# A change to a kernel

A Trainium2 kernel in raw Bass. Each change is traced through the code before it is run; then its result is given, and at the end why.

## The inputs

From the reference program:

~~~python
kernel_name = 'mk_gnn_ffn_d1_gnn_r8_256db6'
~~~

The reference program's inputs, by name, type and shape:

~~~text
x: float32 [2500, 256]
src: int32 [80000]
dst: int32 [80000]
L0_gnn_W: float32 [4, 256, 64]
L0_gnn_a_src: float32 [4, 64]
L0_gnn_a_dst: float32 [4, 64]
L0_ffn_gamma: float32 [256]
L0_ffn_beta: float32 [256]
L0_ffn_Wr: float32 [256, 8]
L0_ffn_br: float32 [8]
L0_ffn_W1: float32 [8, 256, 512]
L0_ffn_b1: float32 [8, 512]
L0_ffn_W2: float32 [8, 512, 256]
L0_ffn_b2: float32 [8, 256]
~~~

## The kernel

This version passes the check below. Parts that the changes do not touch are left out, as marked.

~~~python
import concourse.bass as bass
from concourse import mybir
from contextlib import ExitStack
class Chain:
    def __init__(self, eng, sem):
        self.eng, self.sem, self.done, self.trip, self.per_trip, self.base = eng, sem, 0, 0, 0, 0
    def link(self, ins):
        self.done += 1
        ins.then_inc(self.sem, 1)
        self.eng.wait_ge(self.sem, self.done + self.trip * self.per_trip)
    def enter(self, trip, per_trip):
        self.trip, self.per_trip, self.base = trip, per_trip, self.done
    def leave(self, trips):
        assert self.done - self.base == self.per_trip, (self.done - self.base, self.per_trip)
        self.done = self.base + trips * self.per_trip
        self.trip, self.per_trip = 0, 0
def gat_moe_kernel(nc, x, src, dst, gnn_w, a_src, a_dst, gamma, beta, wr, br, w1, b1, w2, b2, out):
    fp32, bf16, i32 = mybir.dt.float32, mybir.dt.bfloat16, mybir.dt.int32
    ALU = mybir.AluOpType
    ACT = mybir.ActivationFunctionType
    AX = mybir.AxisListType
    P = 128
    N, F = x.shape
    H, _, FO = gnn_w.shape
    HF = H * FO
    KF = F // P
    E = src.shape[0]
    TPR = 5
    RL = TPR * P
    Q = E // RL
    assert Q * RL == E and Q <= P
    NB = (N + P - 1) // P
    LASTB = N - (NB - 1) * P
    CHUNKS = E // P
    G = (CHUNKS + 2 * NB - 1) // 2
    NT = 2 * G
    PH = 32
    NPH = (NT + PH - 1) // PH
    TG = (NPH * PH + P - 1) // P
    TABT = TG * P
    RING = 128
    AHEAD = 80
    SUB = P // PH
    KINDS = 3
    BT = 8
    GB = BT // 2
    NBAT = NT // BT
    PB = PH // BT
    assert NT % BT == 0 and CHUNKS * P == E and RING % PH == 0 and H * PH == P
    MW = HF + H
    NE, _, HID = w1.shape
    FC = HID // P
    BS = P
    TOP = 2
    NBLK = (TOP * N + NE * (BS - 1)) // BS
    EG = (N + BS - 1) // BS
    BIG = 1e38
    EPS = 1e-5
    h_tab = nc.dram_tensor("h_tab", (NB * P, MW), fp32).ap()
    ed_tab = nc.dram_tensor("ed_tab", (TABT * P + NB * P, H), fp32).ap()
    ed_parts = ed_tab[0:TABT * P, :].rearrange("(t i r) h -> i t (r h)", i=SUB, r=PH)
    ds_tab = nc.dram_tensor("ds_tab", (CHUNKS, 2 * P), i32).ap()
    rs_tab = nc.dram_tensor("rs_tab", (TABT, P), fp32).ap()
    chain_tab = nc.dram_tensor("chain_tab", (2, 1 + TABT * SUB), fp32).ap()
    z_tab = nc.dram_tensor("z_tab", (NB * P, F), fp32).ap()
    ys_tab = nc.dram_tensor("ys_tab", (TOP * NB * P + NBLK * BS, F), fp32).ap()
    NH = NBLK
# ... lines 68 to 71 left out
    with ctx:
        def sb(name, shape, dt=fp32):
            return ctx.enter_context(nc.sbuf_tensor(name, shape, dt))
        def sem(name):
            return ctx.enter_context(nc.semaphore(name))
        psum = ctx.enter_context(nc.psum_tensor("psum", [P, 8, 512], fp32))
        bank = [psum[:, i, :] for i in range(8)]
# ... lines 79 to 81 left out
        def early(width, dt=fp32):
            a = ring_flat[:, used[0]:used[0] + width]
            used[0] += width
            return a if dt == fp32 else a.bitcast(dt)
# ... lines 86 to 135 left out
        TB = sb("TB", [P, 2, P])
# ... lines 137 to 139 left out
        OHB = 4
# ... lines 141 to 144 left out
        acc_flat = acc[:, :, :].rearrange("p b w -> p (b w)")
        ident = sb("ident", [P, P])
        ones = sb("ones", [P, P])
        iota_f = sb("iota_f", [P, P])
# ... lines 149 to 151 left out
        KH = KINDS * H
        at_links = [0]
        def link_row(width, rows_=PH):
            a = links[0:rows_, at_links[0]:at_links[0] + width]
            at_links[0] += width
            return a
# ... lines 158 to 172 left out
        NCOL = NE * FC + 2 * KF
        col_rows = edB_flat[0:NCOL, at + NE:at + NE + P]
        col_T = edB_flat[:, at + NE + P:at + NE + P + NCOL]
        b1_T = col_T[:, 0:NE * FC]
        wr_g, wr_b = (edB_flat[:, at + NE + n * KF * NE:at + NE + (n + 1) * KF * NE]
                      .rearrange("p (k e) -> p k e", k=KF) for n in range(2))
        wr_sum, wr_off = (edB_flat[:, at + NE + 2 * KF * NE + n * NE:at + NE + 2 * KF * NE + (n + 1) * NE]
                          for n in range(2))
        assert (2 * KF + 2) * NE <= P
        gamma_col, beta_col = col_T[:, NE * FC:NE * FC + KF], col_T[:, NE * FC + KF:NCOL]
        at += NE + P + NCOL
        assert at <= 192
# ... lines 185 to 198 left out
        n_blk, n_incl, n_excl = late(NE), late(NE), late(NE)
        assert (NPH - 1) * PH % RING == 0 and used[0] <= PH * MW
        used[0] = PH * MW
        x_again_flat = late(NB * F)
        x_again = x_again_flat.rearrange("p (b f) -> p b f", b=NB)
        y_at = used[0]
        w1_all = late(NE * KF * HID).rearrange("p (e w) -> p e w", e=NE)
        FREED = (RING - PH) * MW
        assert used[0] <= FREED
        W2_FIRST = (FREED - used[0]) // (FC * F)
        w2_all = late(NE * FC * F).rearrange("p (e c f) -> p e c f", e=NE, c=FC)
        raw_off = late(NB * NE).rearrange("p (b e) -> p b e", e=NE)
        gran = late(EG)
        n_cmp = late(NE * EG).rearrange("p (e g) -> p e g", e=NE)
        blk_cmp = late(NBLK * (NE - 1)).rearrange("p (j e) -> p j e", j=NBLK)
        blk_f = late(NBLK)
        blk_e = late(NBLK, i32)[0:1, :]
        PAIRS = TOP * NB
        pos_i, lane_i, col_i = (late(PAIRS, i32) for _ in range(3))
        lane_f = late(PAIRS // 2, bf16)
        col_f, lane32 = late(PAIRS), late(PAIRS)
        pair_f = late(PAIRS)
        iota_b = late(P // 2, bf16)
        CH = 10
        assert PAIRS % CH == 0
        col_eq = late(2 * CH * NH // 2, bf16).rearrange("p (u i c) -> p u i c", u=2, i=CH)
        who_b, who_t, node_f, spare = late(NH), late(NH), late(NH), late(NH)
        node_ix, dest_ix = late(NH, i32), late(NH, i32)
        parts = [0]
        def over_x(width):
            a = x_again_flat[:, parts[0]:parts[0] + width]
            parts[0] += width
            assert parts[0] <= NB * F
            return a
        XB = 8
        YB = 4
        xs_in = over_x(XB * F).rearrange("p (u f) -> p u f", u=XB)
        xsT = over_x(2 * KF * BS).rearrange("p (u k n) -> p u k n", u=2, k=KF)
        h_rows = over_x(2 * HID).rearrange("p (u h) -> p u h", u=2)
        hT = exA_flat[:, 0:2 * FC * BS]\
            .rearrange("p (u c n) -> p u c n", u=2, c=FC)
        y_out = shared[:, 0:YB * F].rearrange("p (u f) -> p u f", u=YB)
        OUT_PARTS = ((0, 2), (2, 6), (6, 10), (10, 14), (14, 17), (17, NB))
        ON_PE = (1, 5, 9, 12, 13, 16, 17)
        y_two = ring_flat[:, y_at:y_at + TOP * NB * F].rearrange("p (b k f) -> p b k f", b=NB, k=TOP)
        assert TOP * NB <= 2 * NE * KF * FC // 2 and y_at + TOP * NB * F <= RING * MW
        w_diag = shared[:, YB * F:YB * F + 2 * len(ON_PE) * P].rearrange("p (n k m) -> p n k m", k=TOP, m=P)
        lane_oh = shared[:, 0:PAIRS * P // 2].bitcast(bf16).rearrange("p (i n) -> p i n", i=PAIRS)
        col_oh = exA_flat[:, 0:PAIRS * NH].bitcast(bf16).rearrange("p (i s c) -> p i s c", i=PAIRS, s=2)
        assert used[0] <= RING * MW, used
        s_const, s_pool, s_dve = sem("s_const"), sem("s_pool"), sem("s_dve")
        x_in, w_in, a_in, ends_in = (sem(n) for n in ("x_in", "w_in", "a_in", "ends_in"))
        pads_set, bigs_set, ed_filled = sem("pads_set"), sem("bigs_set"), sem("ed_filled")
        row_diag, row_ends = sem("row_diag"), sem("row_ends")
        here_in, next_in = sem("here_in"), sem("next_in")
        step_made, passed_made, selected = sem("step_made"), sem("passed_made"), sem("selected")
        qb_ready, half_ready, counted, ds_put = (sem(n) for n in ("qb_ready", "half_ready", "counted", "ds_put"))
        q_copied = sem("q_copied")
        brow_in, S_diag, S_done = sem("brow_in"), sem("S_diag"), sem("S_done")
        chunks_ready, lay_in = sem("chunks_ready"), sem("lay_in")
        lay_ready, lay_T, lay_copied = sem("lay_ready"), sem("lay_T"), sem("lay_copied")
        cols_T, row_made, rows_in = sem("cols_T"), sem("row_made"), sem("rows_in")
        rs_stored, rs_in = sem("rs_stored"), sem("rs_in")
        var_ready, std_ready = sem("var_ready"), sem("std_ready")
        X_SETS = ((0, NB),)
        wext_ready = sem("wext_ready")
        xn_ready, xT_done, xT_copied, h_done, h_copied = (
            sem(n) for n in ("xn_ready", "xT_done", "xT_copied", "h_done", "h_copied"))
        h_stored = [sem(f"h_stored{u}") for u in range(2)]
        e_copied = sem("e_copied")
        start_ready, next_done, spos_ready = sem("start_ready"), sem("next_done"), sem("spos_ready")
        ed_put = sem("ed_put")
        X_in = [sem(f"X_in{u}") for u in range(2)]
        early_over, acc_zeroed = sem("early_over"), sem("acc_zeroed")
        flags_made, chain_put, rows_read, rs_laid, seeds_laid = (
            sem(n) for n in ("flags_made", "chain_put", "rows_read", "rs_laid", "seeds_laid"))
        chain_in = [sem(f"chain_in{u}") for u in range(2)]
        gates_made, turned_w, fac_used, fac_in = (sem(n) for n in ("gates_made", "turned_w", "fac_used", "fac_in"))
        gathered = [sem(f"gathered{u}") for u in range(RING // PH)]
        gap_made, fac_made, oh_row_ready, b2_in = (
            sem(n) for n in ("gap_made", "fac_made", "oh_row_ready", "b2_in"))
        z_ready, ex_ready = sem("z_ready"), sem("ex_ready")
        squared, oh_made = sem("squared"), sem("oh_made")
        weighed, batch_done, flushed = sem("weighed"), sem("batch_done"), sem("flushed")
        soft = bank[6]
        sums = [bank[i] for i in range(6)]
        exP = bank[7][:, 0:2 * P].rearrange("p (u e) -> p u e", u=2)
        NSUM = len(sums)
        consts_in, b1_T_done, b1_T_ready = sem("consts_in"), sem("b1_T_done"), sem("b1_T_ready")
        wrg_ready, sums_done, router_ready = (sem(n) for n in ("wrg_ready", "sums_done", "router_ready"))
        norm_ready, normed = sem("norm_ready"), sem("normed")
        SETS = ((0, 4), (4, 12), (12, NB))
        X1_SETS = ((0, 2), (2, 6), (6, 12), (12, NB))
        assert NB % 2 == 0 and SETS[-1][0] < NB - 1
        x_again_in = [sem(f"x_again_in{n}") for n in range(len(SETS))]
        lanes_known, lane_squared, lanes_made = (sem(n) for n in ("lanes_known", "lane_squared", "lanes_made"))
        z_stored, table_in, table_done, where_ready = (
            sem(n) for n in ("z_stored", "table_in", "table_done", "where_ready"))
        xT1_done, xT1_copied, logits_done = (
            sem(n) for n in ("xT1_done", "xT1_copied", "logits_done"))
        gap_ready, gap_exp, mask_ready, ranks_done, pos_ready = (
            sem(n) for n in ("gap_ready", "gap_exp", "mask_ready", "ranks_done", "pos_ready"))
        x1_made, w1_in, w2_in = (sem(n) for n in ("x1_made", "w1_in", "w2_in"))
        xs_got = [sem(f"xs_got{u}") for u in range(XB)]
        xsT_done, xsT_copied, l1_done, gelu_done, l2_done, y_ready = (
            sem(n) for n in ("xsT_done", "xsT_copied", "l1_done", "gelu_done", "l2_done", "y_ready"))
        rows_copied, hT_done = sem("rows_copied"), sem("hT_done")
        y_put = [sem(f"y_put{u}") for u in range(YB)]
        y_in = [sem(f"y_in{n}") for n in range(len(OUT_PARTS))]
        weights_ready, diag_made, summed, summed_copied = (
            sem(n) for n in ("weights_ready", "diag_made", "summed", "summed_copied"))
        combined = sem("combined")
        s_out = sem("s_out")
        block = ctx.enter_context(nc.Block())
        def numbers(engine, table, first, count, lo, hi):
            return nc.values_load_multi_w_load_instructions(
                table[0:1, first:first + count], engines=[engine], min_val=lo, max_val=hi,
                skip_runtime_bounds_check_because="counts of a path that is bounded by its construction")[1]
        NCONST = 9
        FEW = 4
        SUMS_AT = 3
        ROOT_AT = 16
        BR = 32
        assert NB + 1 <= BR
        SPREAD = Q // 16 * 16
        LAST16 = LASTB // 16 * 16
        CHUNKS16 = CHUNKS // 16 * 16
        assert 0 < LAST16 < LASTB and 0 < CHUNKS16 < CHUNKS
        LAYOUT_AT = (6, 7, 8)
        def load_results(queue, n):
            lo, hi = OUT_PARTS[n]
            whole, last = min(hi, NB - 1), (NB - 1) * P
            queue.dma_start(y_two[:, lo:whole, :, :].rearrange("p b k f -> p b (k f)"),
                            ys_tab[TOP * lo * P:TOP * whole * P, :].rearrange("(b p k) f -> p b (k f)", p=P, k=TOP))\
                 .then_inc(y_in[n], 16)
            if hi == NB:
                for a, b in ((0, LAST16), (LAST16, LASTB)):
                    queue.dma_start(y_two[a:b, NB - 1, :, :].rearrange("p k f -> p (k f)"),
                                    ys_tab[TOP * (last + a):TOP * (last + b), :].rearrange("(p k) f -> p (k f)", k=TOP))\
                         .then_inc(y_in[n], 16)
        @block.sync
        def _(sp):
            with nc.allow_non_contiguous_dma(reason="one element a row"):
# ... lines 342 to 383 left out
            def load_chain(f):
                if f >= 2:
                    sp.wait_ge(gates_made, f - 1)
                first = f * PH * SUB
                sp.dma_start(goes[f % 2][:, 0:P], chain_tab[0, first:first + P].partition_broadcast(PH))\
                  .then_inc(chain_in[f % 2], 16)
                sp.dma_start(goes[f % 2][:, P:2 * P + 1], chain_tab[1, first:first + P + 1].partition_broadcast(PH))\
                  .then_inc(chain_in[f % 2], 16)
            def load_X(f):
                if f >= 2:
                    sp.wait_ge(seeds_laid, f - 1)
                for i in range(SUB):
                    sp.dma_start(X[i * PH:(i + 1) * PH, f % 2, :], ed_parts[i, f * PH:(f + 1) * PH, :])\
                      .then_inc(X_in[f % 2], 16)
# ... lines 398 to 402 left out
            load_X(1)
            b1_n = NE * FC
            for to, frm in ((br_bc, br.partition_broadcast(P)),
                            (wr_sb, wr.rearrange("(k p) e -> p k e", p=P)),
# ... lines 407 to 413 left out
            def rows_of(table, first, lo, hi):
                return table[first + lo * P:first + hi * P, :].rearrange("(b p) f -> p b f", p=P)
            def load_w2(e):
                sp.dma_start(w2_all[:, e, :, :], w2[e, :, :].rearrange("(c p) f -> p c f", p=P))\
                  .then_inc(w2_in, 16)
# ... lines 419 to 424 left out
            for e in range(NE):
                sp.dma_start(w1_all[:, e, :].rearrange("p (k h) -> p k h", k=KF),
                             w1[e, :, :].rearrange("(k p) h -> p k h", p=P)).then_inc(w1_in, 16)
            for e in range(W2_FIRST):
                load_w2(e)
# ... lines 430 to 438 left out
            for u in range(YB):
                sp.wait_ge(y_put[u], 16 * ((NBLK - u + YB - 1) // YB))
            for n in range(len(OUT_PARTS)):
                load_results(sp, n)
# ... lines 443 to 450 left out
        def _(pool):
            for m in (ident, shift, corner):
                pool.memset(m[:, :], 0.0).then_inc(s_pool, 1)
            pool.memset(ones[:, :], 1.0).then_inc(s_const, 1)
            pool.wait_ge(s_pool, 3)
            for m, base, mult, width in ((ident, 0, 1, P), (shift, -1, 1, P), (corner, P - 1, P, P)):
                pool.affine_select(out=m[:, :], in_=m[:, :], compare_op=ALU.not_equal, fill=1.0,
                                   base=base, pattern=[[-1, width]], channel_multiplier=mult)\
# ... lines 459 to 464 left out
            pool.indirect_dma_start(
                out=brow[0:BR, :], out_offset=None, in_=dst_rows,
                in_offset=bass.IndirectOffsetOnAxis(ap=qbi[0:BR, 0:1], axis=0)).then_inc(brow_in, 16)
            pool.wait_ge(chunks_ready, 1)
            pool.wait_ge(ds_put, 64)
            for g in range(TG):
                pool.indirect_dma_start(
                    out=lay[:, g, :], out_offset=None, in_=ds_tab,
                    in_offset=bass.IndirectOffsetOnAxis(ap=chunk_i[:, g:g + 1], axis=0)).then_inc(lay_in, 16)
            pool.wait_ge(spos_ready, 1)
            pool.wait_ge(ed_filled, 16 * H)
            for b in range(NB):
                if b % 2 == 0:
                    pool.wait_ge(e_copied, b // 2 + 1)
                pool.indirect_dma_start(
                    out=ed_tab, out_offset=bass.IndirectOffsetOnAxis(ap=spos[:, b:b + 1], axis=0),
                    in_=e_node[:, b, H:2 * H], in_offset=None).then_inc(ed_put, 16)
            pool.wait_ge(h_stored[0], 16 * ((NB // 2 + 1) // 2))
# ... lines 483 to 488 left out
            for t in range(NT):
                if t % BT == 0 and t >= AHEAD:
                    pool.wait_ge(batch_done, (t - AHEAD) // BT + 1)
                pool.indirect_dma_start(
                    out=ring[:, t % RING, :], out_offset=None, in_=h_tab,
                    in_offset=bass.IndirectOffsetOnAxis(ap=srcP[:, t:t + 1], axis=0))\
                    .then_inc(gathered[t // PH % len(gathered)], 16)
            def fetch_slots(j):
                u = j % XB
                if j >= XB:
                    pool.wait_ge(xsT_done, j - XB + 1)
                pool.indirect_dma_start(
                    out=xs_in[:, u, :], out_offset=None, in_=z_tab,
                    in_offset=bass.IndirectOffsetOnAxis(ap=node_ix[:, j:j + 1], axis=0)).then_inc(xs_got[u], 16)
            def put_slots(j):
                pool.wait_ge(y_ready, j + 1)
                pool.indirect_dma_start(
                    out=ys_tab, out_offset=bass.IndirectOffsetOnAxis(ap=dest_ix[:, j:j + 1], axis=0),
                    in_=y_out[:, j % YB, :], in_offset=None).then_inc(y_put[j % YB], 16)
            pool.wait_ge(where_ready, 1)
# ... lines 509 to 511 left out
            pool.wait_ge(where_ready, 2)
            for j in range(NBLK):
                if j and j + XB - 1 < NBLK:
                    fetch_slots(j + XB - 1)
                put_slots(j)
        @block.tensor
        def _(pe):
# ... lines 519 to 522 left out
            def select(b):
                u = 2 * (b % 3)
                pe.wait_ge(passed_made, 1 if b < FEW else 2)
                if b >= 3:
                    pe.wait_ge(counted, b - 2)
                    pe.wait_ge(q_copied, b - 2)
                half = RL // 2
                pe.matmul(bank[u][:, 0:half], passed[0:Q, b, :], row_step[0:Q, 0:half], start=True, stop=True)
                pe.matmul(bank[u + 1][:, 0:half + 1], passed[0:Q, b, :], row_step[0:Q, half:RL + 1],
                          start=True, stop=True).then_inc(selected, 1)
# ... lines 533 to 541 left out
            def transposes(i):
                pe.wait_ge(xn_ready, 2 * i + 2)
                if i >= 2:
                    pe.wait_ge(xT_copied, i - 1)
                for b in range(2):
                    for k in range(KF):
                        last = pe.transpose(bank[i % 2][:, (b * KF + k) * P:(b * KF + k + 1) * P],
                                            xs0[:, 2 * i + b, k * P:(k + 1) * P], ident[:, :])
                last.then_inc(xT_done, 1)
            def project(i):
                pe.wait_ge(xT_copied, i + 1)
                if i >= 2:
                    pe.wait_ge(h_copied, i - 1)
                for b in range(2):
                    for k in range(KF):
                        last = pe.matmul(bank[2 + 2 * (i % 2) + b][:, 0:wide], xT0[:, i % 2, b, k, :],
                                         w_ext[:, k, :], start=(k == 0), stop=(k == KF - 1))
                last.then_inc(h_done, 1)
            def layout_T(n):
                if n == 0:
                    pe.wait_ge(lay_ready, 1)
                else:
                    pe.wait_ge(lay_copied, (1, 3)[n - 1])
                for m in range(4):
                    g = 4 * n + m
                    rows_of_tiles = D_f[:, g, :] if g < TG else s_f[:, g - TG, :]
                    last = pe.transpose(soft[:, m * P:(m + 1) * P], rows_of_tiles, ident[:, :])
                last.then_inc(lay_T, 1)
            transposes(0)
# ... lines 571 to 577 left out
            for i in range(NB // 2):
# ... lines 579 to 583 left out
                if i == LAYOUT_AT[0]:
                    pe.matmul(bank[7][:, 400:400 + TG], shift[:, :], first_key[:, 0:TG], start=True, stop=False)
                    pe.matmul(bank[7][:, 400:400 + TG], corner[:, :], first_key[:, 1:TG + 1], start=False, stop=True)
                    pe.transpose(bank[7][0:2 * TG, 256:256 + P], cols.rearrange("p n g -> p (n g)"), ident[:, :])\
                      .then_inc(cols_T, 1)
            def factor(f):
                pe.wait_ge(oh_row_ready, f)
                if f > 1:
                    pe.wait_ge(fac_used, f - 1)
                return pe.matmul(soft[:, 0:H], oh_row[:, :], fm1[:, :], start=True, stop=True)
            def batch(n):
                pe.wait_ge(weighed, n + 1)
                pe.wait_ge(oh_made, n + 1)
                for g in range(GB):
                    G_at = n * GB + g
                    if G_at >= NSUM:
                        pe.wait_ge(flushed, G_at - NSUM + 1)
                    for r in range(2):
                        t = n * BT + 2 * g + r
                        pe.matmul(sums[G_at % NSUM][:, 0:MW], dst_oh[:, n % OHB, 2 * g + r, :],
                                  ring[:, t % RING, :], start=(r == 0), stop=(r == 1))
                pe.drain().then_inc(batch_done, 1)
            pe.wait_ge(consts_in, 16 * 5)
            pe.transpose(bank[7][:, 0:NCOL], col_rows, ident[0:NCOL, 0:NCOL])\
              .then_inc(b1_T_done, 1)
            pe.wait_ge(wrg_ready, 1)
# ... lines 610 to 626 left out
            def nodes_T(i):
                pe.wait_ge(x1_made, 1 + sum(2 * i + 2 > hi for _, hi in X1_SETS))
                if i >= 2:
                    pe.wait_ge(xT1_copied, i - 1)
                for b in range(2):
                    for k in range(KF):
                        last = pe.transpose(bank[i % 2][:, (k * 2 + b) * P:(k * 2 + b + 1) * P],
                                            acc[:, 2 * i + b, k * P:(k + 1) * P], ident[:, :])
                last.then_inc(xT1_done, 1)
            def router(i):
                pe.wait_ge(xT1_copied, i + 1)
                for b in range(2):
                    at = (2 * i + b) * NE
                    for k in range(KF):
                        last = pe.matmul(bank[2][:, at:at + NE], xT1[:, i % 2, k, b, :], wr_g[:, k, :],
                                         start=(k == 0), stop=(k == KF - 1))
                last.then_inc(logits_done, 1)
            nodes_T(0)
            for i in range(NB // 2):
                if i + 1 < NB // 2:
                    nodes_T(i + 1)
                router(i)
            pe.wait_ge(mask_ready, 1)
            mask_flat = mask.rearrange("p b e -> p (b e)")
            pe.matmul(bank[3][:, 0:NB * NE], upper, mask_flat, start=True, stop=True)
            pe.matmul(bank[4][:, 0:NB * NE], ones[:, :], mask_flat, start=True, stop=True)\
              .then_inc(ranks_done, 1)
            for i in range(PAIRS):
                if i % CH == 0:
                    pe.wait_ge(table_in, i // CH + 1)
                    if i // CH % 2:
                        pe.wait_ge(lanes_made, i // CH // 2 + 1)
                last = pe.matmul(bank[5][:, 0:2 * NH], lane_oh[:, i, :],
                                 col_oh[:, i, :, :].rearrange("p s c -> p (s c)"),
                                 start=(i == 0), stop=(i == PAIRS - 1))
            last.then_inc(table_done, 1)
            for _ in range(4):
                pe.matmul(bank[7], ones[:, :], xn1.rearrange("p b f -> p (b f)")[:, 0:512], start=True, stop=True)
            expert = {}
            def slots_T(j):
                u = j % 2
                pe.wait_ge(xs_got[j % XB], 16 * (j // XB + 1))
                if j >= 2:
                    pe.wait_ge(xsT_copied, KF * (j - 1))
                for k in range(KF):
                    last = pe.transpose(bank[u][:, k * P:(k + 1) * P], xs_in[:, j % XB, k * P:(k + 1) * P],
                                        ident[:, :])
                last.then_inc(xsT_done, 1)
            def layer_1(j):
                u = j % 2
                expert[j] = pe.value_load(blk_e[0:1, j:j + 1], min_val=0, max_val=NE - 1)
                pe.wait_ge(xsT_copied, KF * (j + 1))
                if j >= 2:
                    pe.wait_ge(rows_copied, j - 1)
                for k in range(KF):
                    last = pe.matmul(bank[2 + u][:, 0:HID], xsT[:, u, k, :],
                                     w1_all[:, bass.ds(expert[j], 1), k * HID:(k + 1) * HID]
                                     .rearrange("p e h -> p (e h)"),
                                     start=(k == 0), stop=(k == KF - 1))
                last.then_inc(l1_done, 1)
            def hidden_T(j):
                u = j % 2
                pe.wait_ge(rows_copied, j + 1)
                if j >= 2:
                    pe.wait_ge(gelu_done, FC * (j - 1))
                for c in range(FC):
                    last = pe.transpose(bank[4 + u][:, c * P:(c + 1) * P], h_rows[:, u, c * P:(c + 1) * P],
                                        ident[:, :])
                last.then_inc(hT_done, 1)
            def layer_2(j):
                u = j % 2
                pe.wait_ge(gelu_done, FC * (j + 1))
                if j >= 2:
                    pe.wait_ge(y_ready, j - 1)
                for c in range(FC):
                    last = pe.matmul(bank[6 + u][:, 0:F], hT[:, u, c, :],
                                     w2_all[:, bass.ds(expert[j], 1), c, :].rearrange("p e f -> p (e f)"),
                                     start=(c == 0), stop=(c == FC - 1))
                last.then_inc(l2_done, 1)
            pe.wait_ge(w1_in, 16 * NE)
            pe.wait_ge(w2_in, 16 * NE)
            pe.wait_ge(pos_ready, 1)
            slots_T(0)
            slots_T(1)
            layer_1(0)
            slots_T(2)
            layer_1(1)
            hidden_T(0)
            for j in range(NBLK):
                if j + 2 < NBLK:
                    layer_1(j + 2)
                if j + 3 < NBLK:
                    slots_T(j + 3)
                if j + 1 < NBLK:
                    hidden_T(j + 1)
                layer_2(j)
            for _ in range(8):
                pe.matmul(bank[2], ones[:, :], xn1.rearrange("p b f -> p (b f)")[:, 0:512], start=True, stop=True)
            pe.wait_ge(diag_made, TOP * len(ON_PE))
            for n, b in enumerate(ON_PE):
                part = [lo <= b < hi for lo, hi in OUT_PARTS].index(True)
                pe.wait_ge(y_in[part], 48 if part == len(OUT_PARTS) - 1 else 16)
                if n >= 2:
                    pe.wait_ge(summed_copied, n - 1)
                pe.matmul(bank[n % 2][:, 0:F], ident[:, :], acc[:, b, 0:HF], start=True, stop=False)
                pe.matmul(bank[n % 2][:, 0:F], w_diag[:, n, 0, :], y_two[:, b, 0, :], start=False, stop=False)
                pe.matmul(bank[n % 2][:, 0:F], w_diag[:, n, 1, :], y_two[:, b, 1, :], start=False, stop=True)\
                  .then_inc(summed, 1)
        @block.scalar
        def _(act):
            def count(b):
                act.wait_ge(selected, b + 1)
                u = 2 * (b % 3)
                act.activation(signs[:, b, :, :], psum[:, u:u + 2, 0:RL // 2], ACT.Sign,
                               bias=node_half[:, b:b + 1], accum_out=start[:, b:b + 1]).then_inc(counted, 1)
                act.activation(qn[:, b:b + 1], bank[u + 1][:, RL // 2:RL // 2 + 1], ACT.Copy).then_inc(q_copied, 1)
            def x_root(n):
                lo, hi = X_SETS[n]
                act.wait_ge(var_ready, n + 1)
                act.activation(rstd[:, lo:hi], sm1[:, lo:hi], ACT.Sqrt).then_inc(std_ready, 1)
            def turned(i):
                act.wait_ge(xT_done, i + 1)
                if i >= 2:
                    act.wait_ge(h_done, i - 1)
                act.activation(xT0[:, i % 2, :, :, :].rearrange("p b k n -> p (b k n)"), bank[i % 2],
                               ACT.Copy).then_inc(xT_copied, 1)
            for lo, hi in ((0, SPREAD), (SPREAD, Q - 1)):
                act.dma_start(row_next[lo:hi, :], dst_rows[lo + 1:hi + 1, :]).then_inc(next_in, 16)
            act.dma_start(row_next[Q - 1:Q, :], dst_rows[0:1, :]).then_inc(next_in, 16)
            act.wait_ge(s_const, NCONST)
            act.activation(first_root, ones[:, 0:1], ACT.Sqrt)
# ... lines 758 to 792 left out
            def one_hots(n):
                if n >= OHB:
                    act.wait_ge(batch_done, n - OHB + 1)
                for k in range(BT):
                    t = n * BT + k
                    last = act.activation(dst_oh[:, n % OHB, k, :], iota_f[:, :], ACT.Square, scale=-1.0,
                                          bias=Dcol[:, t:t + 1])
                last.then_inc(squared, 1)
                act.wait_ge(squared, n + 1)
                batch = dst_oh[:, n % OHB, :, :].rearrange("p t d -> p (t d)")
                act.activation(batch, batch, ACT.Relu, scale=-1.0, bias=ones[:, 0:1]).then_inc(oh_made, 1)
            def lay_seeds(f):
                act.wait_ge(X_in[f % 2], 16 * SUB * (f // 2 + 1))
                if f >= 2:
                    act.wait_ge(z_ready, f - 1)
                act.activation(seeds[:, f % 2, :].rearrange("p (h r) -> p h r", h=H),
                               X[:, f % 2, :].rearrange("p (r h) -> p h r", h=H), ACT.Copy).then_inc(seeds_laid, 1)
            def exponents(f):
                act.wait_ge(z_ready, f + 1)
                if f:
                    act.wait_ge(turned_w, f)
                act.activation(Ex[:, :], Z[:, :], ACT.Exp).then_inc(ex_ready, 1)
                if f:
                    act.wait_ge(gap_made, f)
                    act.activation(fm[:, :], old[:, :], ACT.Exp).then_inc(fac_made, 1)
# ... lines 818 to 841 left out
            def root(n):
                lo, hi = SETS[n]
                act.wait_ge(var_ready, n + 1 + len(X_SETS))
                act.activation(rstd1[:, lo:hi], tmp1[:, lo:hi], ACT.Sqrt).then_inc(std_ready, 1)
            def normalise(n):
                act.wait_ge(norm_ready, n + 1)
                for b in range(*SETS[n]):
                    act.activation(xn1[:, b, :], acc[:, b, 0:HF], ACT.Identity, scale=rstd1[:, b:b + 1],
                                   bias=shift1[:, b:b + 1]).then_inc(normed, 1)
            def nodes_T(lo, hi):
                for i in range(lo, hi):
                    act.wait_ge(xT1_done, i + 1)
                    if i >= 2:
                        act.wait_ge(logits_done, i - 1)
                    act.activation(xT1[:, i % 2, :, :, :].rearrange("p k b n -> p (k b n)"), bank[i % 2],
                                   ACT.Copy).then_inc(xT1_copied, 1)
            nodes_T(0, 5)
            root(0)
            nodes_T(5, 7)
            root(1)
            nodes_T(7, 8)
            normalise(0)
            nodes_T(8, 9)
            root(2)
            nodes_T(9, NB // 2)
            normalise(1)
            normalise(2)
            act.wait_ge(gap_ready, 1)
            act.activation(w_b, tmp1, ACT.Exp).then_inc(gap_exp, 1)
            act.wait_ge(lanes_known, 1)
            for n in range(1, PAIRS // CH, 2):
                for i in range(n * CH, (n + 1) * CH):
                    last = act.activation(lane_oh[:, i, :], iota_f[:, :], ACT.Square, scale=-1.0,
                                          bias=lane32[:, i:i + 1])
                last.then_inc(lane_squared, 1)
                act.wait_ge(lane_squared, n // 2 + 1)
                of = lane_oh[:, n * CH:(n + 1) * CH, :].rearrange("p i n -> p (i n)")
                act.activation(of, of, ACT.Relu, scale=-1.0, bias=ones[:, 0:1]).then_inc(lanes_made, 1)
            act.activation(fm[:, :], fm[:, :], ACT.Gelu)
            act.wait_ge(weights_ready, 1)
            for n, b in enumerate(ON_PE):
                for k, w in enumerate((w_a, w_b)):
                    act.activation(w_diag[:, n, k, :], ident[:, :], ACT.Copy, scale=w[:, b:b + 1]).then_inc(diag_made, 1)
            def hidden(j):
                u = j % 2
                e = act.value_load(blk_e[0:1, j:j + 1], min_val=0, max_val=NE - 1)
                if j >= 2:
                    act.wait_ge(l2_done, j - 1)
                act.wait_ge(hT_done, j + 1)
                for c in range(FC):
                    act.activation(hT[:, u, c, :], bank[4 + u][:, c * P:(c + 1) * P], ACT.Gelu,
                                   bias=b1_T[:, bass.ds(e * FC + c, 1)]).then_inc(gelu_done, 1)
            act.wait_ge(pos_ready, 1)
            act.wait_ge(b1_T_ready, 1)
            for j in range(NBLK):
                hidden(j)
            for n, b in enumerate(ON_PE):
                act.wait_ge(summed, n + 1)
                act.activation(acc[:, b, 0:HF], bank[n % 2][:, 0:F], ACT.Copy).then_inc(summed_copied, 1)
            act.wait_ge(combined, NB - len(ON_PE))
            for lo, hi in ((0, LAST16), (LAST16, LASTB)):
                act.dma_start(out[(NB - 1) * P + lo:(NB - 1) * P + hi, :], acc[lo:hi, NB - 1, 0:F]).then_inc(s_out, 16)
        @block.vector
        def _(v):
            c = Chain(v, s_dve)
            v.memset(xs0[:, NB - 1, :], 0.0).then_inc(pads_set, 1)
            v.memset(bigs, -BIG).then_inc(bigs_set, 1)
            for t in (part_ends, C):
                v.memset(t[:, :], 0.0)
            v.memset(A_row[:, 0:1], -BIG)
            v.memset(D_row[:, P:P + 1], -BIG)
            v.memset(RS_all[:, :, P:P + 1], -BIG)
            v.wait_ge(ends_in, 16)
            c.link(v.tensor_copy(ends_f[0:Q, :], ends_i[0:Q, :]))
            v.wait_ge(s_const, NCONST)
            v.tensor_scalar(diag[0:Q, :], ident[0:Q, 0:Q], ends_f[0:Q, 0:1], None, ALU.mult)\
             .then_inc(row_diag, 1)
            c.link(v.tensor_scalar(inner[0:Q, :], pcol[0:Q, :], Q - 1.5, None, ALU.is_lt))
            c.link(v.scalar_tensor_tensor(end_1[0:Q, :], ends_f[0:Q, :], 1.0, inner[0:Q, :], ALU.add, ALU.mult))
            c.link(v.tensor_scalar(end_of[0:Q, :], iota_f[0:Q, 0:NB], -float(P), end_1[0:Q, 0:1], ALU.mult, ALU.add))
            def node_passes(lo, hi):
                v.tensor_tensor(passed[0:Q, lo:hi, :], iota_f[0:Q, :].unsqueeze(1).broadcast_to([Q, hi - lo, P]),
                                end_of[0:Q, lo:hi].unsqueeze(2).broadcast_to([Q, hi - lo, P]), ALU.is_ge)\
                 .then_inc(passed_made, 1)
            node_passes(0, FEW)
            v.wait_ge(row_ends, 1)
            c.link(v.tensor_scalar(q_tmp, bank[7][:, 0:Q], p128[:, 0:1], None,
# ... lines 929 to 940 left out
            c.link(v.scalar_tensor_tensor(S_col[0:BR, :], qbm[0:BR, :], float(RL), cnt[0:BR, :], ALU.mult, ALU.add))
            v.tensor_scalar(diagS[0:NB + 1, :], ident[0:NB + 1, 0:NB + 1], S_col[0:NB + 1, 0:1], None, ALU.mult)\
             .then_inc(S_diag, 1)
            v.wait_ge(S_done, 1)
# ... lines 945 to 986 left out
            def x_normal(lo, hi):
                for b in range(lo, hi):
                    v.tensor_scalar(xs0[:, b, :], xs0[:, b, :], mean[:, b:b + 1], rstd[:, b:b + 1],
                                    ALU.subtract, ALU.mult).then_inc(xn_ready, 1)
# ... lines 991 to 993 left out
            def score_columns(k):
                for s in range(2):
                    c.link(v.tensor_tensor(w_tmp[:, s, :], w_ext[:, k, 0:HF], a_bc[:, s, :], ALU.mult))
                return v.tensor_reduce(
                    w_ext[:, k, HF:wide], w_tmp.rearrange("p s (h o) -> p (s h) o", h=H), AX.X, ALU.add)
# ... lines 999 to 1055 left out
            def flush(n):
                blks = numbers(mybir.EngineType.DVE, blk_i, n * GB, GB, 0, NB - 1)
                v.wait_ge(batch_done, n + 1)
                for g in range(GB):
                    a = acc[:, bass.ds(blks[g], 1), :].rearrange("p b w -> p (b w)")
                    v.tensor_tensor(a, a, sums[(n * GB + g) % NSUM][:, 0:MW], ALU.add).then_inc(flushed, 1)
                    v.wait_ge(flushed, n * GB + g + 1)
            def gates(f):
                w, before, behind = goes[f % 2][:, 0:P], goes[f % 2][:, P:2 * P], goes[f % 2][:, P + 1:2 * P + 1]
                v.wait_ge(chain_in[f % 2], 32 * (f // 2 + 1))
                v.tensor_tensor(gF, w, before, ALU.add)
                v.tensor_tensor(gB, w, behind, ALU.add)
                v.tensor_scalar(cF, before, mF[:, 0:1], None, ALU.mult)
                v.tensor_scalar(cB, behind, mB[:, 0:1], None, ALU.mult).then_inc(gates_made, 1)
                v.wait_ge(seeds_laid, f + 1)
                c.link(v.tensor_tensor_scan(runs[:, 2, :], RS_all[:, f, 0:P], seeds[:, f % 2, :], -BIG,
                                            ALU.add, ALU.max))
                v.wait_ge(gates_made, f + 1)
# ... lines 1074 to 1114 left out
            def factor(f):
                if f:
                    v.wait_ge(fac_made, f)
                    v.tensor_scalar(fm1[:, :], fm[:, :], -1.0, None, ALU.add).then_inc(oh_row_ready, 1)
            def turn(f):
                v.wait_ge(ex_ready, f + 1)
                v.transpose(exP[:, f % 2, :], Ex[:, :]).then_inc(turned_w, 1)
            def rescale(f):
                blk = numbers(mybir.EngineType.DVE, blk_i, f * PH // 2, 1, 0, NB - 1)[0]
                v.tensor_scalar(fac[:, :], soft[:, 0:H], 1.0, None, ALU.add).then_inc(fac_used, 1)
                v.wait_ge(fac_used, f)
                num = acc[:, bass.ds(blk, 1), 0:HF].rearrange("p b (h o) -> p (b h) o", h=H)
                den = acc[:, bass.ds(blk, 1), HF:MW].rearrange("p b h -> p (b h)")
                v.tensor_tensor(num, num, fac[:, :].unsqueeze(2).broadcast_to([P, H, FO]), ALU.mult)
                c.link(v.tensor_tensor(den, den, fac[:, :], ALU.mult))
            def weigh(n):
                f, t0 = n // PB, n * BT
                at, of = t0 % RING, t0 % PH
                if n % PB == 0:
                    v.wait_ge(turned_w, f + 1)
                ex = exP[:, f % 2, :].rearrange("p (h t) -> p t h", h=H)[:, of:of + BT, :]
                msg = ring[:, at:at + BT, 0:HF].rearrange("p t (h o) -> p t h o", h=H)
                v.tensor_tensor(msg, msg, ex.unsqueeze(3).broadcast_to([P, BT, H, FO]), ALU.mult)
                v.tensor_copy(ring[:, at:at + BT, HF:MW], ex).then_inc(weighed, 1)
# ... lines 1139 to 1193 left out
            def sum_x(n):
                lo, hi = X1_SETS[n]
                of = slice(lo, hi)
                c.link(v.tensor_tensor(x1_h[:, of, :, :], x1_h[:, of, :, :],
                                       rden[:, of, :].unsqueeze(3).broadcast_to([P, hi - lo, H, FO]), ALU.mult))
                for m, (first, end) in enumerate(SETS):
                    if first < hi and lo < end:
                        v.wait_ge(x_again_in[m], 48 if end == NB else 16)
                v.scalar_tensor_tensor(x1[:, of, :], x1[:, of, :], 0.0, x_again[:, of, :], ALU.max, ALU.add)\
                 .then_inc(x1_made, 1)
# ... lines 1204 to 1219 left out
            def scales(n):
                of = slice(*SETS[n])
                v.wait_ge(std_ready, n + 1 + len(X_SETS))
                c.link(v.reciprocal(rstd1[:, of], rstd1[:, of]))
                v.scalar_tensor_tensor(shift1[:, of], mean1[:, of], -1.0, rstd1[:, of],
                                       ALU.mult, ALU.mult).then_inc(norm_ready, 1)
# ... lines 1226 to 1244 left out
            def each_b(t):
                return t.unsqueeze(1).broadcast_to([P, NB, NE])
            def each_e(t):
                return t.unsqueeze(2).broadcast_to([P, NB, NE])
# ... lines 1249 to 1291 left out
            of_node = col_f.rearrange("p (k b) -> p k b", k=TOP)
            c.link(v.scalar_tensor_tensor(of_node, of_node, 1.0, valid.unsqueeze(1).broadcast_to([P, TOP, NB]),
                                          ALU.add, ALU.mult))
            for n in range(PAIRS // CH):
                of = slice(n * CH, (n + 1) * CH)
                if n % 2 == 0:
                    v.tensor_tensor(lane_oh[:, of, :], iota_b.unsqueeze(1).broadcast_to([P, CH, P]),
                                    lane_f[:, of].unsqueeze(2).broadcast_to([P, CH, P]), ALU.is_equal)
                c.link(v.tensor_tensor(col_eq[:, n % 2, :, :],
                                       iota_f[:, 1:1 + NH].unsqueeze(1).broadcast_to([P, CH, NH]),
                                       col_f[:, of].unsqueeze(2).broadcast_to([P, CH, NH]), ALU.is_equal))
                c.link(v.tensor_scalar(col_oh[:, of, 0, :], col_eq[:, n % 2, :, :], pcol[:, 0:1], None, ALU.mult))
                v.tensor_tensor(col_oh[:, of, 1, :], col_eq[:, n % 2, :, :],
                                pair_f[:, of].unsqueeze(2).broadcast_to([P, CH, NH]), ALU.mult)\
                 .then_inc(table_in, 1)
                v.wait_ge(table_in, n + 1)
            c.link(v.tensor_tensor(blk_cmp, n_excl[:, 1:NE].unsqueeze(1).broadcast_to([P, NBLK, NE - 1]),
                                   iota_f[:, 0:NBLK].unsqueeze(2).broadcast_to([P, NBLK, NE - 1]),
                                   ALU.is_le))
            c.link(v.tensor_reduce(blk_f, blk_cmp, AX.X, ALU.add))
            v.tensor_copy(blk_e, blk_f[0:1, :]).then_inc(pos_ready, 1)
            v.wait_ge(table_done, 1)
            lane_of, pair_of = bank[5][:, 0:NH], bank[5][:, NH:2 * NH]
            c.link(v.tensor_scalar(who_t, pair_of, NB + 0.5, float(NB), ALU.is_gt, ALU.mult))
            c.link(v.tensor_tensor(who_b, pair_of, who_t, ALU.subtract))
            c.link(v.tensor_scalar(who_b, who_b, -1.0, 0.0, ALU.add, ALU.max))
            c.link(v.scalar_tensor_tensor(who_b, who_b, float(P), lane_of, ALU.mult, ALU.add))
            v.tensor_copy(node_ix, who_b).then_inc(where_ready, 1)
            c.link(v.tensor_scalar(node_f, pair_of, NB + 0.5, None, ALU.is_gt))
            c.link(v.scalar_tensor_tensor(node_f, who_b, float(TOP), node_f, ALU.mult, ALU.add))
            c.link(v.scalar_tensor_tensor(spare, pair_of, 0.0, spare, ALU.is_equal, ALU.mult))
            v.tensor_tensor(dest_ix, node_f, spare, ALU.add).then_inc(where_ready, 1)
            def turned_copy(j):
                u = j % 2
                v.wait_ge(xsT_done, j + 1)
                if j >= 2:
                    v.wait_ge(l1_done, j - 1)
                for k in range(KF):
                    v.tensor_scalar(xsT[:, u, k, :], bank[u][:, k * P:(k + 1) * P], gamma_col[:, k:k + 1],
                                    beta_col[:, k:k + 1], ALU.mult, ALU.add).then_inc(xsT_copied, 1)
            def rows_copy(j):
                u = j % 2
                v.wait_ge(l1_done, j + 1)
                if j >= 2:
                    v.wait_ge(hT_done, j - 1)
                v.tensor_copy(h_rows[:, u, :], bank[2 + u][:, 0:HID]).then_inc(rows_copied, 1)
            def add_b2(j):
                e = v.value_load(blk_e[0:1, j:j + 1], min_val=0, max_val=NE - 1)
                v.wait_ge(l2_done, j + 1)
                if j >= YB:
                    v.wait_ge(y_put[j % YB], 16 * (j // YB))
                v.tensor_tensor(y_out[:, j % YB, :], bank[6 + j % 2][:, 0:F],
                                b2_bc[:, bass.ds(e, 1), :].rearrange("p e f -> p (e f)"), ALU.add)\
                 .then_inc(y_ready, 1)
            v.wait_ge(gap_exp, 1)
            c.link(v.tensor_scalar(w_a, w_b, 1.0, None, ALU.add))
            c.link(v.reciprocal(w_a, w_a))
            v.tensor_tensor(w_b, w_b, w_a, ALU.mult).then_inc(weights_ready, 1)
            v.wait_ge(pos_ready, 1)
            v.wait_ge(b2_in, 16)
            turned_copy(0)
            turned_copy(1)
            rows_copy(0)
            turned_copy(2)
            rows_copy(1)
            for j in range(NBLK):
                if j + 2 < NBLK:
                    rows_copy(j + 2)
                if j + 3 < NBLK:
                    turned_copy(j + 3)
                add_b2(j)
            for n, (lo, hi) in enumerate(OUT_PARTS):
                v.wait_ge(y_in[n], 48 if hi == NB else 16)
                for b in range(lo, hi):
                    if b in ON_PE:
                        continue
                    row = x1[:, b, :]
                    c.link(v.scalar_tensor_tensor(row, y_two[:, b, 0, :], w_a[:, b:b + 1], row, ALU.mult, ALU.add))
                    v.scalar_tensor_tensor(row, y_two[:, b, 1, :], w_b[:, b:b + 1], row, ALU.mult, ALU.add)\
                     .then_inc(combined, 1)
_INS = ["x", "src", "dst", "L0_gnn_W", "L0_gnn_a_src", "L0_gnn_a_dst", "L0_ffn_gamma", "L0_ffn_beta",
        "L0_ffn_Wr", "L0_ffn_br", "L0_ffn_W1", "L0_ffn_b1", "L0_ffn_W2", "L0_ffn_b2"]
def kernel(**inputs):
    import numpy as _np
    import concourse.bacc as _bacc
    from concourse import mybir as _mybir
    from concourse.bass_utils import run_bass_kernel_spmd as _run
    nc = _bacc.Bacc("TRN2", target_bir_lowering=False, num_devices=1)
    arrays, args = {}, []
    for name in _INS:
        a = _np.ascontiguousarray(inputs[name])
        arrays[f"in_{name}"] = a
        args.append(nc.dram_tensor(f"in_{name}", a.shape, _mybir.dt.from_np(a.dtype), kind="ExternalInput").ap())
    x = inputs["x"]
    args.append(nc.dram_tensor("out", x.shape, _mybir.dt.from_np(_np.dtype("float32")), kind="ExternalOutput").ap())
    gat_moe_kernel(nc, *args)
    r = _run(nc, [arrays], core_ids=[0])
    return r.results[0]["out"]
~~~

## The check

Each version is built for the chip and then run in the instruction-level simulator with its race detector on. The run must end, and the outputs must be finite and agree with the reference within bounds. A version can fail by a data race, a semaphore race, a deadlock, NaN or inf, wrong values, a read of memory that it has not written, or a refusal by the build. The simulator fills memory that was never written with NaN and refuses most reads of bytes that still belong to an earlier tile.

## Change 1, to the kernel above

~~~diff
--- before.py
+++ after.py
@@ -232,9 +232,10 @@
             return a
         XB = 8
         YB = 4
+        HB = 2
         xs_in = over_x(XB * F).rearrange("p (u f) -> p u f", u=XB)
         xsT = over_x(2 * KF * BS).rearrange("p (u k n) -> p u k n", u=2, k=KF)
-        h_rows = over_x(2 * HID).rearrange("p (u h) -> p u h", u=2)
+        w1_now = over_x(2 * KF * HID).rearrange("p (u k h) -> p u k h", u=2, k=KF)
         hT = exA_flat[:, 0:2 * FC * BS]\
             .rearrange("p (u c n) -> p u c n", u=2, c=FC)
         y_out = shared[:, 0:YB * F].rearrange("p (u f) -> p u f", u=YB)
@@ -302,7 +303,7 @@
         xs_got = [sem(f"xs_got{u}") for u in range(XB)]
         xsT_done, xsT_copied, l1_done, gelu_done, l2_done, y_ready = (
             sem(n) for n in ("xsT_done", "xsT_copied", "l1_done", "gelu_done", "l2_done", "y_ready"))
-        rows_copied, hT_done = sem("rows_copied"), sem("hT_done")
+        w1_picked = sem("w1_picked")
         y_put = [sem(f"y_put{u}") for u in range(YB)]
         y_in = [sem(f"y_in{n}") for n in range(len(OUT_PARTS))]
         weights_ready, diag_made, summed, summed_copied = (
@@ -675,24 +676,15 @@
             def layer_1(j):
                 u = j % 2
                 expert[j] = pe.value_load(blk_e[0:1, j:j + 1], min_val=0, max_val=NE - 1)
+                pe.wait_ge(w1_picked, j + 1)
                 pe.wait_ge(xsT_copied, KF * (j + 1))
-                if j >= 2:
-                    pe.wait_ge(rows_copied, j - 1)
-                for k in range(KF):
-                    last = pe.matmul(bank[2 + u][:, 0:HID], xsT[:, u, k, :],
-                                     w1_all[:, bass.ds(expert[j], 1), k * HID:(k + 1) * HID]
-                                     .rearrange("p e h -> p (e h)"),
-                                     start=(k == 0), stop=(k == KF - 1))
-                last.then_inc(l1_done, 1)
-            def hidden_T(j):
-                u = j % 2
-                pe.wait_ge(rows_copied, j + 1)
-                if j >= 2:
-                    pe.wait_ge(gelu_done, FC * (j - 1))
+                if j >= HB:
+                    pe.wait_ge(gelu_done, FC * (j - HB + 1))
                 for c in range(FC):
-                    last = pe.transpose(bank[4 + u][:, c * P:(c + 1) * P], h_rows[:, u, c * P:(c + 1) * P],
-                                        ident[:, :])
-                last.then_inc(hT_done, 1)
+                    for k in range(KF):
+                        last = pe.matmul(bank[2 + j % HB][:, c * P:(c + 1) * P], w1_now[:, u, k, c * P:(c + 1) * P],
+                                         xsT[:, u, k, :], start=(k == 0), stop=(k == KF - 1))
+                    last.then_inc(l1_done, 1)
             def layer_2(j):
                 u = j % 2
                 pe.wait_ge(gelu_done, FC * (j + 1))
@@ -703,22 +695,17 @@
                                      w2_all[:, bass.ds(expert[j], 1), c, :].rearrange("p e f -> p (e f)"),
                                      start=(c == 0), stop=(c == FC - 1))
                 last.then_inc(l2_done, 1)
-            pe.wait_ge(w1_in, 16 * NE)
             pe.wait_ge(w2_in, 16 * NE)
             pe.wait_ge(pos_ready, 1)
             slots_T(0)
             slots_T(1)
             layer_1(0)
             slots_T(2)
-            layer_1(1)
-            hidden_T(0)
             for j in range(NBLK):
-                if j + 2 < NBLK:
-                    layer_1(j + 2)
+                if j + 1 < NBLK:
+                    layer_1(j + 1)
                 if j + 3 < NBLK:
                     slots_T(j + 3)
-                if j + 1 < NBLK:
-                    hidden_T(j + 1)
                 layer_2(j)
             for _ in range(8):
                 pe.matmul(bank[2], ones[:, :], xn1.rearrange("p b f -> p (b f)")[:, 0:512], start=True, stop=True)
@@ -887,9 +874,9 @@
                 e = act.value_load(blk_e[0:1, j:j + 1], min_val=0, max_val=NE - 1)
                 if j >= 2:
                     act.wait_ge(l2_done, j - 1)
-                act.wait_ge(hT_done, j + 1)
                 for c in range(FC):
-                    act.activation(hT[:, u, c, :], bank[4 + u][:, c * P:(c + 1) * P], ACT.Gelu,
+                    act.wait_ge(l1_done, FC * j + c + 1)
+                    act.activation(hT[:, u, c, :], bank[2 + j % HB][:, c * P:(c + 1) * P], ACT.Gelu,
                                    bias=b1_T[:, bass.ds(e * FC + c, 1)]).then_inc(gelu_done, 1)
             act.wait_ge(pos_ready, 1)
             act.wait_ge(b1_T_ready, 1)
@@ -1325,16 +1312,17 @@
                 u = j % 2
                 v.wait_ge(xsT_done, j + 1)
                 if j >= 2:
-                    v.wait_ge(l1_done, j - 1)
+                    v.wait_ge(l1_done, FC * (j - 1))
                 for k in range(KF):
                     v.tensor_scalar(xsT[:, u, k, :], bank[u][:, k * P:(k + 1) * P], gamma_col[:, k:k + 1],
                                     beta_col[:, k:k + 1], ALU.mult, ALU.add).then_inc(xsT_copied, 1)
-            def rows_copy(j):
+            def pick_w1(j):
                 u = j % 2
-                v.wait_ge(l1_done, j + 1)
+                e = v.value_load(blk_e[0:1, j:j + 1], min_val=0, max_val=NE - 1)
                 if j >= 2:
-                    v.wait_ge(hT_done, j - 1)
-                v.tensor_copy(h_rows[:, u, :], bank[2 + u][:, 0:HID]).then_inc(rows_copied, 1)
+                    v.wait_ge(l1_done, FC * (j - 1))
+                v.tensor_copy(w1_now[:, u, :, :].rearrange("p k h -> p (k h)"),
+                              w1_all[:, bass.ds(e, 1), :].rearrange("p e w -> p (e w)")).then_inc(w1_picked, 1)
             def add_b2(j):
                 e = v.value_load(blk_e[0:1, j:j + 1], min_val=0, max_val=NE - 1)
                 v.wait_ge(l2_done, j + 1)
@@ -1349,14 +1337,15 @@
             v.tensor_tensor(w_b, w_b, w_a, ALU.mult).then_inc(weights_ready, 1)
             v.wait_ge(pos_ready, 1)
             v.wait_ge(b2_in, 16)
+            v.wait_ge(w1_in, 16 * NE)
+            pick_w1(0)
+            pick_w1(1)
             turned_copy(0)
             turned_copy(1)
-            rows_copy(0)
             turned_copy(2)
-            rows_copy(1)
             for j in range(NBLK):
                 if j + 2 < NBLK:
-                    rows_copy(j + 2)
+                    pick_w1(j + 2)
                 if j + 3 < NBLK:
                     turned_copy(j + 3)
                 add_b2(j)
~~~

### Trace

1. The diff, hunk by hunk.
   - Views: `HB = 2` is added. `h_rows` (2·HID columns of the `x_again` area) becomes `w1_now` (2·KF·HID columns).
   - Semaphores: `rows_copied` and `hT_done` go, and `w1_picked` comes.
   - PE `layer_1`: it waits on `w1_picked` and `gelu_done`, has `w1_now` as stationary and `xsT` as moving operand, writes `bank[2 + j % HB]` in FC column slices, and increments `l1_done` once per slice. `hidden_T` is removed.
   - PE order: the `w1_in` wait goes, and `layer_1` runs one block ahead instead of two.
   - ACT `hidden`: it waits on `l1_done` per slice and reads `bank[2 + j % HB]`.
   - DVE: `turned_copy` counts `l1_done` in FC units, `rows_copy` becomes `pick_w1`, and `w1_in` is waited for here.

2. Sizes. `PH = 32` and `H * PH == P` give H = 4. `ON_PE` reaches 17, `NB % 2 == 0`, and `PAIRS % CH == 0` with PAIRS = 2·NB and CH = 10 makes NB a multiple of 5. NB = 20 is the fitting value, because `assert NB + 1 <= BR` caps it at 31. The `over_x` total is 8F for `xs_in`, 2·KF·128 = 2F for `xsT`, and 2·KF·HID = 2·FC·F for `w1_now`. The limit is NB·F = 20F. One bank held HID fp32 columns in the earlier `bank[2 + u][:, 0:HID]`, so HID ≤ 512 and FC ≤ 4. The total is at most 18F, so the assert in `over_x` holds. The assert on `y_two` needs 40 ≤ NE·KF·FC. FC is more than one by the whole slice structure, with 4 the likely value (HID = 512).

3. Does `w1_now` overwrite live data? The bytes run from 10F to at most 18F of `x_again`. The printed reader is `sum_x` on DVE, whose last set (12, NB) precedes every later mask, rank and table step on the same queue. The arriving DMAs were waited for by `x_again_in`. `h_rows` already entered the blocks of that last set when FC is 4. The layout of `xn1` is in lines left out, so nothing is claimed of it. No conflict shows in the printed lines.

4. Is `w1_all` ready, and is it kept long enough? DVE runs `v.wait_ge(w1_in, 16 * NE)` before `pick_w1(0)`, and every load increments by 16, so all NE loads have landed. `y_two` overlays `w1_all`, and `load_results` waits for all `y_put`. The last `y_put` needs `y_ready`, which needs `l2_done`, then `gelu_done`, then `l1_done`, then `w1_picked` for block NBLK−1. The last read of `w1_all` is therefore finished before the overlay is written.

5. Is the arithmetic the same? `w1_now[:, u, k, c*P:(c+1)*P]` has 128 features on partitions and 128 hidden columns. `xsT[:, u, k, :]` has the same features on partitions and 128 slots. The matmul forms lhsT.T @ rhs, thus [hidden, slot], which is what the transpose produced before. The bias column `e * FC + c` is indexed per hidden partition. `pick_w1` copies KF·HID elements in (k h) order, matching `w1_all`. Both matmul operands sit in SBUF as fp32, and the copy is legal on DVE.

6. Do the accumulation groups in one bank disturb each other? Slice c runs k = 0 with start and k = KF−1 with stop before slice c+1 starts. The start flag of slice 1 clears written bits of the bank, not data, and slice 0 is already complete. The values survive.

7. Can the queues stall? PE: `slots_T(0)`, `slots_T(1)`, then `layer_1(0)` needing `w1_picked` 1 and `xsT_copied` KF. DVE delivers picks 0 and 1 and copies 0 and 1 without needing `l1_done`. `turned_copy(2)` needs `l1_done` FC, from `layer_1(0)`, and `xsT_done` 3. In trip 0, DVE `pick_w1(2)` needs FC, and `turned_copy(3)` needs 2·FC and `xsT_done` 4. PE gives both through `layer_1(1)` and `slots_T(3)` ahead of `layer_2(0)`. In a middle trip j = 5, PE `layer_1(6)` needs `w1_picked` 7, issued in DVE trip 4, `xsT_copied` 7·KF, from DVE trip 3, and `gelu_done` 5·FC, from `hidden(4)`. In the last trip only `layer_2` and `add_b2` remain. No cycle appears.

8. Are buffers reused too early? `pick_w1(j)` waits `l1_done` FC·(j−1), so `layer_1(j-2)` has finished with half u. `turned_copy(j)` uses the same count for `xsT`. `layer_1(j)` waits `gelu_done` FC·(j−1), so `hidden(j-2)` has left the bank. The eight filler matmuls into `bank[2]` follow `layer_2(NBLK-1)`, which waited for every gelu. Each semaphore has one incrementing engine, and the thresholds are cumulative.

9. What may touch `bank[2 + j % HB]` at the same time within one block? For j = 0, PE writes bank 2 columns 0..127 and increments `l1_done` to 1. It then goes straight on to `bank[2][:, 128:256]`: no wait stands inside the c loop. ACT meets `act.wait_ge(l1_done, FC * j + c + 1)`, which for c = 0 is 1, and reads `bank[2][:, 0:128]` on all 128 partitions. Nothing orders that read with PE's writes of slice 1, nor with slices 2 and 3 when FC is 4.

10. Do disjoint columns make step 9 harmless? The Trainium skill's PSUM page says that a TensorE write and a ScalarE read in one bank and one 32-partition quadrant at once raise `PSUM_COLLISION`, whatever the columns, and that readers mostly get wrong data. Both accesses span all four quadrants here. The earlier code waited `hT_done`, incremented once after all FC transposes, block j+1's transposes went to the other of banks 4 and 5, and block j+2's waited for block j's `gelu_done`, so PE was never in the bank ACT read. The new per-slice increment removes that separation.

11. Does it recur? For j = 1 the same happens in bank 3 with counts FC+1 and up, and for j = 7 in bank 3 with 7·FC+1. The only block-level guard, `gelu_done`, protects against block j−2, not against slices of the same block. With FC at least 2, every block has an unordered pair, and PE's continuation is immediate, so overlap is the usual schedule.

12. Other uses of the bank group: banks 2 and 3 held logits and ranks, and PE waits `pos_ready` before the first slot work, as those DVE reads feed `pos_ready`. `layout_copies`, `stats`, `weights` and `x_stats` are partly left out and do not decide this.

13. Weighing. Space, values, waits and reuse hold. The fault is the PE write beside the ACT read in one PSUM bank inside each block's slices, first met at block 0 between slices 0 and 1. The forecast is a race report as a PSUM bank conflict. The remaining doubt is whether the detector compares banks or only bytes, since the bytes are disjoint.

Verdict before the run: it fails with a data race (chance of passing: 20 in 100).

### Result

The version failed with a data race.

~~~text
PsumBankConflict: PSUM bank conflict (core 0): Activation READ(psum) and the earlier PE WRITE(psum) both use PSUM bank 2, partitions 0-31, and nothing orders them: the earlier instruction is PE instruction #966 and engine Activation is only synchronized with PE instructions through #960.
Prior Instruction I-4635 :  PE Matmult out=[dt.float32@psum_set+1408:[[4096, 128], [1, 128]]] in=[dt.float32@ring_set+10496:[[33280, 128], [1, 128]], dt.float32@ring_set+11776:[[33280, 128], [1, 128]]] start_tensor_calc=False stop_tensor_calc=True tile_size=(128, 128) tile_position=(0, 0)  update:S[l1_done]++1
Current Instruction I-8620 : ACT Activation out=[dt.float32@RS_all_set:[[2709, 128], [1, 128]]] in=[dt.float32@psum_set+1024:[[4096, 128], [1, 128]], dt.float32@tail_consts_set:R[Activation_tmp_8618][[192, 128], [1, 1]], 1, 0] func=ActivationFunctionType.Gelu  update:S[gelu_done]++1
~~~

## Trying a fix

Steps 9 and 10 found it: PE #966, at `psum_set+1408`, is block 0's slice 3 in bank 2, while Activation reads slice 0 at `psum_set+1024`, synchronized only through #960. The read must wait for all FC increments of its block; PE's buffering can stay.

~~~diff
--- before.py
+++ after.py
@@ -875,6 +875,6 @@
                 if j >= 2:
                     act.wait_ge(l2_done, j - 1)
+                act.wait_ge(l1_done, FC * (j + 1))
                 for c in range(FC):
-                    act.wait_ge(l1_done, FC * j + c + 1)
                     act.activation(hT[:, u, c, :], bank[2 + j % HB][:, c * P:(c + 1) * P], ACT.Gelu,
                                    bias=b1_T[:, bass.ds(e * FC + c, 1)]).then_inc(gelu_done, 1)
~~~

The count FC * (j + 1) is reached only after block j's last slice, so PE has left that bank before the first Gelu. Block j+1 goes to the other bank, and block j+2 waits for block j's gelu_done. No wait inside `layer_1(j)` needs `hidden(j)`, so no cycle is added. The space total is unchanged at 18F of 20F. What remains is a left-out alias of the wider `w1_now`, or a second fault that the first one hid. Chance of passing: 90 in 100.

The patched version passed the check.

The run confirms that one wait for all FC slices removes the conflict; the patched version was not run on a chip. It cures the fault with no order that the one-bank layout does not need. It gives up the release of ACT slice by slice, and the FC increments per block remain. "18F of 20F" takes NB = 20, an inference of step 2; the printed limit is NB·F. "block 0's slice 3" is likely: the message's bank fits any even block.

## Why change 1 failed

The deciding rule is that of the Trainium skill's PSUM page: TensorE and ScalarE must be kept apart by bank and quadrant, not by column. Before the change, one `hT_done` after all FC transposes, alternate banks 4 and 5 and the `gelu_done` wait before a bank's reuse did that. On a chip, overlapping accesses would raise `PSUM_COLLISION`, status 1004, with mostly wrong data for the reader.

The trace in hindsight. Steps 9 and 10 decided it. Recounted: 8F + 2F + 8F = 18F against NB·F; block 6 needs `w1_picked` 7 and `gelu_done` 5·FC; block 7's first slice gives 7·FC + 1.

The message settles FC = 4 and the doubt in step 13: the detector compares banks, not only bytes. Step 13 expected slices 0 and 1; the reported pair is slices 0 and 3, from the same missing order. NB = 20 in step 2 was inferred, and its reason is not sound: an even multiple of 5 from 18 up to the cap of 31 can also be 30. Step 3 left `xn1` open, and step 12's claim that the reads of banks 2 and 3 feed `pos_ready` rests partly on left-out lines. The patched version passed, so neither point hid a second fault that the check finds.

To carry over. When a semaphore increment is moved from the end of a group of matmuls to each slice, check that the slice released to ScalarE or VectorE shares no PSUM bank and quadrant with the slices TensorE writes next, unless a wait orders the read and those writes; disjoint columns do not separate them.
